# Head masks packed four to a 32-bit word, the raw float adjacency used as both mask operand and fp8 matmul weight, and one shared slot semaphore for both rings

A Trainium2 kernel in raw Bass, reviewed for correctness before it was run.

## The reference

~~~python
import numpy as np
import jax
import jax.numpy as jnp
def _softmax(x, axis=-1):
    return jax.nn.softmax(x, axis=axis)
def _gelu(x):
    return jax.nn.gelu(x, approximate=True)
def _silu(x):
    return jax.nn.silu(x)
def _sigmoid(x):
    return jax.nn.sigmoid(x)
def _layernorm(x, axis=-1, eps=1e-05):
    m = jnp.mean(x, axis=axis, keepdims=True)
    v = jnp.var(x, axis=axis, keepdims=True)
    return (x - m) / jnp.sqrt(v + eps)
def _scatter_add(tgt, idx, src, axis=0):
    return tgt.at[idx].add(src)
def _segment_sum(src, seg, n):
    return jax.ops.segment_sum(src, seg, n)
kernel_name = 'mk_adj_resnorm_d1_adj_r2_348090'
def setup_inputs(seed: int=0):
    np.random.seed(seed)
    _w = jnp.asarray
    def _rec_inputs():
        import jax
        import jax.numpy as jnp
        _gk = jax.random.key(seed)
        x = -9.806e-05 + 1 * jax.random.normal(jax.random.fold_in(_gk, 1), (8192, 128), jnp.float32)
        _w = (1.0 + jnp.arange(8192, dtype=jnp.float32)) ** (-0.5)
        _w = _w / _w.mean()
        _pij = jnp.clip(0.00195312 * _w[:, None] * _w[None, :], 0.0, 1.0)
        _a = jax.random.uniform(jax.random.fold_in(_gk, 2), (8192, 8192)) < _pij
        _a = jnp.logical_or(_a, jnp.eye(8192, dtype=bool))
        _af = _a.astype(jnp.float32)
        adj = _af
        return (x, adj)
    x, adj = _rec_inputs()
    def _L0_gnn_setup():
        import jax, jax.numpy as jnp
        import numpy as np
        N, F_IN, HEADS, F_OUT = (2048, 128, 4, 32)
        DENSITY = 0.05
        key = jax.random.key(seed)
        k_x, k_adj, k_w, k_as, k_ad, k_b = jax.random.split(key, 6)
        x = jax.random.normal(k_x, (N, F_IN), dtype=jnp.float32)
        adj = (jax.random.uniform(k_adj, (N, N)) < DENSITY).astype(jnp.float32)
        adj = jnp.maximum(adj, jnp.eye(N, dtype=jnp.float32))
        weight = jax.random.normal(k_w, (HEADS * F_OUT, F_IN), dtype=jnp.float32) * 0.1
        att_src = jax.random.normal(k_as, (1, HEADS, F_OUT), dtype=jnp.float32) * 0.1
        att_dst = jax.random.normal(k_ad, (1, HEADS, F_OUT), dtype=jnp.float32) * 0.1
        bias = jax.random.normal(k_b, (HEADS * F_OUT,), dtype=jnp.float32) * 0.1
        return {'x': x, 'adj_matrix': adj, 'weight': weight, 'att_src': att_src, 'att_dst': att_dst, 'bias': bias}
    _L0_gnn_all = _L0_gnn_setup()
    _L0_gnn_in = {k: v for k, v in _L0_gnn_all.items() if k in ('weight', 'att_src', 'att_dst', 'bias')}
    del _L0_gnn_all
    return {'x': x, 'adj': adj, 'L0_gnn_weight': _L0_gnn_in['weight'], 'L0_gnn_att_src': _L0_gnn_in['att_src'], 'L0_gnn_att_dst': _L0_gnn_in['att_dst'], 'L0_gnn_bias': _L0_gnn_in['bias']}
def reference(x, adj, L0_gnn_weight, L0_gnn_att_src, L0_gnn_att_dst, L0_gnn_bias):
    import jax
    import jax.numpy as jnp
    def _L0_gnn_ref(x, adj_matrix, weight, att_src, att_dst, bias):
        import jax, jax.numpy as jnp
        import numpy as np
        N, F_IN, HEADS, F_OUT = (2048, 128, 4, 32)
        DENSITY = 0.05
        n = x.shape[0]
        heads = att_src.shape[1]
        f_out = weight.shape[0] // heads
        h_prime = (x @ weight.T).reshape(n, heads, f_out)
        alpha_src = jnp.sum(h_prime * att_src, axis=-1)
        alpha_dst = jnp.sum(h_prime * att_dst, axis=-1)
        C = alpha_src[None, :, :] + alpha_dst[:, None, :]
        adj_t = adj_matrix.T[..., None]
        tau = adj_t * jnp.exp(jnp.maximum(0.2 * C, C))
        tau_sum = jnp.sum(tau, axis=1, keepdims=True)
        att_weights = tau / tau_sum
        z = jnp.einsum('mnh,nhf->mhf', adj_t * att_weights, h_prime)
        return z.reshape(n, heads * f_out) + bias
    x = _layernorm(x + _L0_gnn_ref(x, adj, L0_gnn_weight, L0_gnn_att_src, L0_gnn_att_dst, L0_gnn_bias), axis=-1)
    return x
_drawn_inputs = setup_inputs
def setup_inputs(seed=0):
    import zlib
    import numpy as np
    out = dict(_drawn_inputs(seed))
    spreads = {}
    factors = {}
    for name, (base, spread) in spreads.items():
        noise = np.random.default_rng([zlib.crc32(name.encode()), seed]).standard_normal(out[name].shape)
        drawn = base * np.exp(spread * noise) if base else spread * noise
        out[name] = jnp.asarray(drawn.astype(out[name].dtype))
    for name, factor in factors.items():
        out[name] = (out[name] * factor).astype(out[name].dtype)
    return out
~~~

## The kernel before

This version passed the check below.

~~~python
from contextlib import ExitStack
import concourse.bass as bass
from concourse import mybir
ALU = mybir.AluOpType
ACT = mybir.ActivationFunctionType
AX = mybir.AxisListType
F32 = mybir.dt.float32
F16 = mybir.dt.float16
F8 = mybir.dt.float8e4
U8 = mybir.dt.uint8
I32 = mybir.dt.int32
P = 128
ONE8 = 56.0
STEEP = 2.0 ** 30
FEATURE_SCALE = 2.0 ** 13
REST_SCALE = 2.0 ** 11
LEAK = 0.2
EPS = 1e-5
JG = 4
MASK_RING = 4
ADJ_RING = 4
TPB = 4
IB = TPB * P
ACT_SHARE = (9, 9)
def gat_resnorm(nc, x, adj, weight, att_src, att_dst, bias, out):
    N, K = x.shape
    HEADS, FO = att_src.shape[1], att_src.shape[2]
    HF = HEADS * FO
    NT = N // P
    NB = N // IB
    NG = NT // JG
    V = FO + 1
    SPAN = 4 * V
    HALF = 2 * V
    assert K == P and HF == P and N % IB == 0 and NT % JG == 0 and NG % MASK_RING == 0 and NG % ADJ_RING == 0
    assert NB % 2 == 0 and 3 * SPAN <= 512 and NT // TPB == NB
    XC = NT // ADJ_RING
    dT_dram = nc.dram_tensor("dT_scratch", (HEADS, N), F32).ap()
    with ExitStack() as ctx:
        def sb(name, shape, dt=F32):
            return ctx.enter_context(nc.sbuf_tensor(name, shape, dt))
        def sem(name):
            return ctx.enter_context(nc.semaphore(name))
        ps = ctx.enter_context(nc.psum_tensor("ps", [P, 8, 512], F32))
        feat = sb("feat", [P, NT, HEADS, SPAN], F16)
        adj_f = sb("adj_f", [P, ADJ_RING, JG * IB])
        masks = sb("masks", [P, MASK_RING, JG * HEADS * IB // 4])
        adj8 = sb("adj8", [P, MASK_RING, JG * IB // 4])
        d_rows = sb("d_rows", [P, 2, HEADS * IB])
        s_neg = sb("s_neg", [P, NT, HEADS])
        s_steep = sb("s_steep", [P, NT, HEADS])
        q_all = sb("q_all", [P, NT, HEADS])
        head_size = sb("head_size", [P, HEADS])
        rest = sb("rest", [P, TPB, 12, V])
        sums = sb("sums", [P, TPB, 12, V])
        tail_part = sb("tail_part", [P, TPB, HEADS, V])
        main_part = sb("main_part", [P, TPB, HEADS, V])
        inv_den = sb("inv_den", [P, TPB, HEADS])
        xb = sb("xb", [P, TPB, HF])
        y = sb("y", [P, TPB, HF])
        y_out = sb("y_out", [P, TPB, HF])
        stats = sb("stats", [P, TPB, 6])
        mean_var = sb("mean_var", [P, TPB, 2])
        var_eps = sb("var_eps", [P, TPB])
        rstd = sb("rstd", [P, TPB])
        minus_half = sb("minus_half", [P, TPB])
        bias_rows = sb("bias_rows", [P, HF])
        ident = sb("ident", [P, P])
        ones = sb("ones", [8, P])
        w_nat = sb("w_nat", [P, K])
        att = sb("att", [P, 2])
        head_mask = sb("head_mask", [P, HEADS])
        att_cols = sb("att_cols", [P, 8])
        w_ext = sb("w_ext", [P, HF + 8])
        xT = sb("xT", [P, 2, 512])
        dT_stage = sb("dT_stage", [HEADS, 2, 512])
        sd = sb("sd", [P, NT, 8])
        part_max = sb("part_max", [P, 8])
        row_max = sb("row_max", [8, 1])
        diag_max = sb("diag_max", [8, 8])
        glob = sb("glob", [P, 8])
        inv_size = sb("inv_size", [P, HEADS])
        s_rel = sb("s_rel", [P, NT, HEADS])
        d_rel = sb("d_rel", [P, NT, HEADS])
        wgt = sb("wgt", [P, 2, NT, HEADS])
        wgt_n = sb("wgt_n", [P, 2, NT, HEADS])
        val = d_rows
        xs = adj_f[:, :, :].rearrange("p r (t k) -> p (r t) k", k=K)
        hp = masks[:, :, :].rearrange("p r (t k) -> p (r t) k", k=HF)
        adj_v = adj_f[:, :, :].rearrange("p r (j n) -> p r j n", j=JG)
        m_u8 = masks[:, :, :].bitcast(U8).rearrange("p r (j h n) -> p r j h n", j=JG, h=HEADS)
        m_f8 = masks[:, :, :].bitcast(F8).rearrange("p r (j h n) -> p r j h n", j=JG, h=HEADS)
        m_w = masks[:, :, :].bitcast(I32).rearrange("p r (j h n) -> p r j h n", j=JG, h=HEADS)
        a_u8 = adj8[:, :, :].bitcast(U8)
        a_f8 = adj8[:, :, :].bitcast(F8).rearrange("p r (j n) -> p r j n", j=JG)
        a_w = adj8[:, :, :].bitcast(I32).rearrange("p r (j a n) -> p r j a n", j=JG, a=1)
        d_v = d_rows[:, :, :].rearrange("p b (h n) -> p b h n", h=HEADS)
        by_part = sums[:, :, 0:8, :].rearrange("p t (h q) v -> p t h q v", q=2)
        w_in = sem("w_in")
        x_in = [sem(f"x_in{r}") for r in range(ADJ_RING)]
        consts = sem("consts")
        wt_psum = sem("wt_psum")
        w_ready = sem("w_ready")
        xT_psum = sem("xT_psum")
        xT_sbuf = sem("xT_sbuf")
        proj_psum = sem("proj_psum")
        h_copied = sem("h_copied")
        sd_copied = sem("sd_copied")
        dT_copied = sem("dT_copied")
        dT_out = [sem("dT_out0"), sem("dT_out1")]
        prep = sem("prep")
        max_psum = sem("max_psum")
        exps = sem("exps")
        val_ready = sem("val_ready")
        high_done = sem("high_done")
        val_rest = sem("val_rest")
        rest_done = sem("rest_done")
        den_done = sem("den_done")
        adj_in = [sem(f"adj_in{r}") for r in range(ADJ_RING)]
        adj_used = sem("adj_used")
        d_in = [sem("d_in0"), sem("d_in1")]
        d_used_v = sem("d_used_v")
        d_used_s = sem("d_used_s")
        cmp_s = sem("cmp_s")
        cmp_v = sem("cmp_v")
        masks_ready = sem("masks_ready")
        mask_free = sem("mask_free")
        tile_done = sem("tile_done")
        rest_copied = sem("rest_copied")
        psum_free = sem("psum_free")
        epi = sem("epi")
        xb_in = sem("xb_in")
        xb_ready = sem("xb_ready")
        y_ready = sem("y_ready")
        mv_ready = sem("mv_ready")
        rstd_step = sem("rstd_step")
        norm_done = sem("norm_done")
        stored = sem("stored")
        def chunks(q):
            return slice(q * 16, q * 16 + 16)
        block = ctx.enter_context(nc.Block())
        @block.sync
        def _(sp):
            sp.dma_start(w_nat[:, :], weight).then_inc(w_in, 16)
            with nc.allow_non_contiguous_dma(reason="two columns of 128 values"):
                sp.dma_start(att[:, 0:1], att_src.rearrange("a h (f o) -> (a h f) o", o=1)).then_inc(w_in, 16)
                sp.dma_start(att[:, 1:2], att_dst.rearrange("a h (f o) -> (a h f) o", o=1)).then_inc(w_in, 16)
            sp.dma_start(bias_rows[:, :], bias.rearrange("(a n) -> a n", a=1).to_broadcast([P, HF])).then_inc(w_in, 16)
            for r in range(ADJ_RING):
                sp.dma_start(xs[:, r * XC:(r + 1) * XC, :],
                             x[r * XC * P:(r + 1) * XC * P, :].rearrange("(t p) k -> p t k", p=P)).then_inc(x_in[r], 16)
            for c in range(NT // 4):
                sp.wait_ge(dT_copied, c + 1)
                if c >= 2:
                    sp.wait_ge(dT_out[c % 2], 16 * (c // 2))
                sp.dma_start(dT_dram[:, c * 512:(c + 1) * 512], dT_stage[:, c % 2, :]).then_inc(dT_out[c % 2], 16)
            def load_d(b, parity):
                sp.dma_start(d_v[:, parity, :, :],
                             dT_dram[:, bass.ds(b * IB, IB)].rearrange("(a h) n -> a h n", a=1)
                             .to_broadcast([P, HEADS, IB])).then_inc(d_in[parity], 16)
            def load_xb(b):
                sp.dma_start(xb[:, :, :], x[bass.ds(b * IB, IB), :].rearrange("(t p) k -> p t k", p=P)).then_inc(xb_in, 16)
            def store(b):
                sp.dma_start(out[bass.ds(b * IB, IB), :].rearrange("(t p) k -> p t k", p=P), y_out[:, :, :]).then_inc(stored, 16)
            sp.wait_ge(dT_out[0], 16 * (NT // 8))
            sp.wait_ge(dT_out[1], 16 * (NT // 8))
            sp.wait_ge(rest_done, 8)
            load_d(0, 0)
            def block_loads(b, parity, first=False, last=False):
                for g in range(NG):
                    r = g % ADJ_RING
                    if first and g < ADJ_RING:
                        sp.wait_ge(xT_psum, (g + 1) * XC // 4)
                    else:
                        sp.wait_ge(adj_used, b * NG + (g - ADJ_RING + 1))
                    sp.dma_start(adj_v[:, r, :, :],
                                 adj[g * JG * P:(g + 1) * JG * P, bass.ds(b * IB, IB)]
                                 .rearrange("(j p) n -> p j n", p=P)).then_inc(adj_in[r], 16)
                    if g == NG // 2:
                        if not first:
                            sp.wait_ge(norm_done, b)
                            store(b - 1)
                        load_xb(b)
                        if not last:
                            if not first:
                                sp.wait_ge(d_used_v, b)
                                sp.wait_ge(d_used_s, b)
                            load_d(b + 1, 1 - parity)
            block_loads(0, 0, first=True)
            block_loads(1, 1)
            with sp.Fori(1, NB // 2 - 1) as pair:
                block_loads(pair * 2, 0)
                block_loads(pair * 2 + 1, 1)
            block_loads(NB - 2, 0)
            block_loads(NB - 1, 1, last=True)
            sp.wait_ge(norm_done, NB)
            store(NB - 1)
            sp.wait_ge(stored, 16 * NB)
        @block.gpsimd
        def _(gp):
            gp.memset(ident[:, :], 0.0).then_inc(consts, 1)
            gp.memset(head_mask[:, :], 0.0).then_inc(consts, 1)
            gp.memset(ones[:, :], 1.0).then_inc(consts, 1)
            gp.memset(minus_half[:, :], -0.5).then_inc(consts, 1)
            gp.wait_ge(consts, 4)
            gp.affine_select(out=ident[:, :], in_=ident[:, :], compare_op=ALU.not_equal, fill=1.0,
                             base=0, pattern=[[-1, P]], channel_multiplier=1).then_inc(consts, 1)
            gp.affine_select(out=head_mask[:, :], in_=head_mask[:, :], compare_op=ALU.is_gt, fill=1.0,
                             base=0, pattern=[[FO, HEADS]], channel_multiplier=-1).then_inc(consts, 1)
            gp.wait_ge(consts, 6)
            gp.affine_select(out=head_mask[:, :], in_=head_mask[:, :], compare_op=ALU.is_gt, fill=0.0,
                             base=FO, pattern=[[FO, HEADS]], channel_multiplier=-1).then_inc(consts, 1)
            def per_block(b):
                gp.wait_ge(xb_in, b * 16 + 16)
                gp.tensor_tensor(xb[:, :, :], xb[:, :, :],
                                 bias_rows[:, :].rearrange("p (a n) -> p a n", a=1).to_broadcast([P, TPB, HF]),
                                 ALU.add).then_inc(xb_ready, 1)
                gp.wait_ge(mv_ready, b + 1)
                gp.nop(nofuse=True)
                gp.tensor_scalar(var_eps[:, :], mean_var[:, :, 1], EPS, 1.0, ALU.add, ALU.mult).then_inc(rstd_step, 1)
                gp.wait_ge(rstd_step, b * 2 + 1)
                gp.tensor_tensor(rstd[:, :], var_eps[:, :], minus_half[:, :], ALU.pow).then_inc(rstd_step, 1)
            gp.wait_ge(w_in, 64)
            with gp.Fori(0, NB) as b:
                per_block(b)
        @block.tensor
        def _(pe):
            pe.wait_ge(w_in, 64)
            pe.wait_ge(consts, 5)
            pe.transpose(ps[:, 0, 0:P], w_nat[:, :], ident[:, :]).then_inc(wt_psum, 1)
            pe.wait_ge(w_ready, 1)
            pe.matmul(ps[:, 1, 0:8], w_nat[:, :], att_cols[:, :], start=True, stop=True).then_inc(wt_psum, 1)
            pe.wait_ge(w_ready, 3)
            def turn(c):
                bank = 4 * (c % 2)
                if c % 4 == 0:
                    pe.wait_ge(x_in[c // 4], 16)
                if c >= 2:
                    pe.wait_ge(xT_sbuf, c - 1)
                for t in range(4):
                    mm = pe.transpose(ps[:, bank, t * P:(t + 1) * P], xs[:, 4 * c + t, :], ident[:, :])
                mm.then_inc(xT_psum, 1)
            turn(0)
            for c in range(NT // 4):
                if c + 1 < NT // 4:
                    turn(c + 1)
                bank, half = 4 * (c % 2), c % 2
                pe.wait_ge(xT_sbuf, c + 1)
                if c >= 2:
                    pe.wait_ge(h_copied, c - 1)
                    pe.wait_ge(sd_copied, c - 1)
                    pe.wait_ge(dT_copied, c - 1)
                for t in range(4):
                    tile = xT[:, half, t * P:(t + 1) * P]
                    pe.matmul(ps[:, bank + 1, t * P:(t + 1) * P], tile, w_ext[:, 0:HF], start=True, stop=True)
                    pe.matmul(ps[:, bank + 2, t * 8:(t + 1) * 8], tile, w_ext[:, HF:HF + 8], start=True, stop=True)
                pe.matmul(ps[0:HEADS, bank + 3, :], w_ext[:, HF + 4:HF + 8], xT[:, half, :],
                          start=True, stop=True).then_inc(proj_psum, 1)
            pe.wait_ge(prep, 4)
            pe.transpose(ps[0:8, 0, 0:P], part_max[:, :], ident[:, :]).then_inc(max_psum, 1)
            pe.wait_ge(prep, 6)
            pe.matmul(ps[:, 4, 0:8], ones[:, :], diag_max[:, :], start=True, stop=True).then_inc(max_psum, 1)
            pe.wait_ge(prep, 7)
            pe.wait_ge(h_copied, NT // 4)
            pe.wait_ge(rest_done, 8)
            pe.wait_ge(den_done, 6)
            pe.sem_inc(mask_free, MASK_RING)
            with pe.Fori(0, NB) as b:
                for g in range(NG):
                    slot = g % MASK_RING
                    pe.wait_ge(masks_ready, b * NG + (g + 1))
                    pe.nop(nofuse=True)
                    for t in range(TPB):
                        if g == 0:
                            pe.wait_ge(psum_free, b * TPB + (t + 1))
                            pe.nop(nofuse=True)
                        cols = slice(t * P, (t + 1) * P)
                        for j in range(JG):
                            jt = g * JG + j
                            first, last = jt == 0, jt == NT - 1
                            for h in range(3):
                                pe.matmul(ps[:, 2 * t, h * SPAN:(h + 1) * SPAN], m_f8[:, slot, j, h, cols],
                                          feat[:, jt, h, :], start=first and h == 0, stop=last and h == 2,
                                          skip_group_check=True)
                            pe.matmul(ps[:, 2 * t + 1, 0:SPAN], m_f8[:, slot, j, 3, cols],
                                      feat[:, jt, 3, :], start=first, stop=False, skip_group_check=True)
                            mm = pe.matmul(ps[:, 2 * t + 1, SPAN:SPAN + HEADS * HALF], a_f8[:, slot, j, cols],
                                           feat[:, jt, :, HALF:SPAN], start=False, stop=last, skip_group_check=True)
                        if g == NG - 1:
                            mm.then_inc(tile_done, 1)
                        elif t == TPB - 1:
                            mm.then_inc(mask_free, 1)
                    if g == NG - 1:
                        pe.wait_ge(tile_done, b * TPB + TPB)
                        pe.sem_inc(mask_free, 1)
        @block.scalar
        def _(act):
            for c in range(NT // 4):
                act.wait_ge(proj_psum, c + 1)
                act.activation(hp[:, 4 * c:4 * c + 4, :], ps[:, 4 * (c % 2) + 1, :].rearrange("p (t k) -> p t k", t=4),
                               ACT.Copy).then_inc(h_copied, 1)
            act.wait_ge(prep, 9)
            act.activation(wgt[:, 0, :, :], s_rel[:, :, :], ACT.Exp).then_inc(exps, 1)
            act.activation(wgt[:, 1, :, :], s_rel[:, :, :], ACT.Exp, scale=LEAK).then_inc(exps, 1)
            act.activation(q_all[:, :, :], d_rel[:, :, :], ACT.Exp, scale=1.0 - LEAK).then_inc(exps, 1)
            for n in range(8):
                q, part = n // 2, n % 2
                v = val[:, part, :].rearrange("p (t h f) -> p t h f", t=16, h=HEADS)
                act.wait_ge(val_ready, n + 1)
                act.activation(feat[:, chunks(q), :, part * HALF:part * HALF + FO], v, ACT.Copy).then_inc(high_done, 1)
                act.wait_ge(val_rest, n + 1)
                act.activation(feat[:, chunks(q), :, part * HALF + V:part * HALF + V + FO], v, ACT.Copy,
                               scale=REST_SCALE).then_inc(rest_done, 1)
            def compare(b, parity, g):
                slot = g % MASK_RING
                act.wait_ge(mask_free, b * NG + (g + 1))
                if g == 0:
                    act.wait_ge(d_in[parity], (b - parity) * 8 + 16)
                act.nop(nofuse=True)
                for n in range(ACT_SHARE[g % 2]):
                    j, h = n // HEADS, n % HEADS
                    jt = g * JG + j
                    op = act.activation(m_f8[:, slot, j, h, :], d_v[:, parity, h, :], ACT.Sigmoid,
                                        scale=STEEP, bias=s_steep[:, jt, h:h + 1], saturate=False)
                op.then_inc(cmp_s, 1)
                if g == NG - 1:
                    act.wait_ge(cmp_s, b * NG + NG)
                    act.sem_inc(d_used_s, 1)
            def copy_rest(b):
                for t in range(TPB):
                    act.wait_ge(tile_done, b * TPB + (t + 1))
                    if t == 0:
                        act.wait_ge(psum_free, b * TPB + TPB)
                    for bank in range(2):
                        op = act.activation(rest[:, t, 6 * bank:6 * bank + 6, :],
                                            ps[:, 2 * t + bank, 0:12 * V].rearrange("p (q l v) -> p q l v", l=2, v=V)[:, :, 1, :],
                                            ACT.Copy, scale=1.0 / REST_SCALE)
                    op.then_inc(rest_copied, 1)
            def rotated(b, parity, last=False):
                for g in range(2, NG):
                    compare(b, parity, g)
                if not last:
                    compare(b + 1, 1 - parity, 0)
                copy_rest(b)
                if not last:
                    compare(b + 1, 1 - parity, 1)
            act.preload_act_table(ACT.Sigmoid)
            compare(0, 0, 0)
            compare(0, 0, 1)
            with act.Fori(0, NB // 2 - 1) as pair:
                rotated(pair * 2, 0)
                rotated(pair * 2 + 1, 1)
            rotated(NB - 2, 0)
            rotated(NB - 1, 1, last=True)
        @block.vector
        def _(dve):
            dve.wait_ge(w_in, 64)
            dve.wait_ge(consts, 7)
            dve.tensor_scalar(att_cols[:, 0:HEADS], head_mask[:, :], att[:, 0:1], None, ALU.mult)
            dve.tensor_scalar(att_cols[:, HEADS:8], head_mask[:, :], att[:, 1:2], None, ALU.mult).then_inc(w_ready, 1)
            dve.wait_ge(wt_psum, 1)
            dve.tensor_copy(w_ext[:, 0:HF], ps[:, 0, 0:P]).then_inc(w_ready, 1)
            dve.wait_ge(wt_psum, 2)
            dve.tensor_copy(w_ext[:, HF:HF + 8], ps[:, 1, 0:8]).then_inc(w_ready, 1)
            for c in range(NT // 4 + 1):
                bank, half = 4 * (c % 2), c % 2
                if c < NT // 4:
                    dve.wait_ge(xT_psum, c + 1)
                    if c >= 2:
                        dve.wait_ge(proj_psum, c - 1)
                    dve.tensor_copy(xT[:, half, :], ps[:, bank, :]).then_inc(xT_sbuf, 1)
                if c >= 1:
                    e = c - 1
                    bank, half = 4 * (e % 2), e % 2
                    dve.wait_ge(proj_psum, e + 1)
                    dve.tensor_copy(sd[:, 4 * e:4 * e + 4, :],
                                    ps[:, bank + 2, 0:32].rearrange("p (t k) -> p t k", t=4)).then_inc(sd_copied, 1)
                    if e >= 2:
                        dve.wait_ge(dT_out[half], 16 * (e // 2))
                    dve.tensor_copy(dT_stage[:, half, :], ps[0:HEADS, bank + 3, :]).then_inc(dT_copied, 1)
            dve.wait_ge(sd_copied, NT // 4)
            dve.wait_ge(h_copied, NT // 4)
            for h in range(HEADS):
                dve.tensor_reduce(part_max[:, h:h + 1], hp[:, :, h * FO:(h + 1) * FO], AX.XY, ALU.max,
                                  apply_absolute_value=True).then_inc(prep, 1) if h < 3 else \
                    dve.tensor_reduce(part_max[:, h:h + 1], hp[:, :, h * FO:(h + 1) * FO], AX.XY, ALU.max,
                                      apply_absolute_value=True)
            dve.tensor_reduce(part_max[:, HEADS:8], sd[:, :, 0:HEADS].rearrange("p t h -> p h t"), AX.X,
                              ALU.max).then_inc(prep, 1)
            dve.wait_ge(max_psum, 1)
            dve.tensor_reduce(row_max[:, :], ps[0:8, 0, 0:P], AX.X, ALU.max).then_inc(prep, 1)
            dve.wait_ge(prep, 5)
            dve.tensor_scalar(diag_max[:, :], ident[0:8, 0:8], row_max[:, 0:1], None, ALU.mult).then_inc(prep, 1)
            dve.wait_ge(max_psum, 2)
            dve.tensor_copy(glob[:, :], ps[:, 4, 0:8]).then_inc(prep, 1)
            dve.wait_ge(prep, 7)
            dve.tensor_tensor(s_rel[:, :, :], sd[:, :, 0:HEADS],
                              glob[:, HEADS:8].rearrange("p (a h) -> p a h", a=1).to_broadcast([P, NT, HEADS]),
                              ALU.subtract).then_inc(prep, 1)
            dve.tensor_tensor(d_rel[:, :, :], sd[:, :, HEADS:8],
                              glob[:, HEADS:8].rearrange("p (a h) -> p a h", a=1).to_broadcast([P, NT, HEADS]),
                              ALU.add).then_inc(prep, 1)
            dve.tensor_scalar(head_size[:, :], glob[:, 0:HEADS], 1e-30, None, ALU.max).then_inc(prep, 1)
            dve.tensor_scalar(s_neg[:, :, :], sd[:, :, 0:HEADS], -1.0, None, ALU.mult).then_inc(prep, 1)
            dve.tensor_scalar(s_steep[:, :, :], sd[:, :, 0:HEADS], STEEP, None, ALU.mult).then_inc(prep, 1)
            dve.wait_ge(prep, 10)
            dve.reciprocal(inv_size[:, :], head_size[:, :]).then_inc(prep, 1)
            dve.wait_ge(exps, 2)
            dve.tensor_scalar(wgt[:, :, :, :], wgt[:, :, :, :], FEATURE_SCALE, None, ALU.mult).then_inc(prep, 1)
            dve.wait_ge(prep, 14)
            dve.tensor_tensor(wgt_n[:, :, :, :].rearrange("p q t h -> p (q t) h"),
                              wgt[:, :, :, :].rearrange("p q t h -> p (q t) h"),
                              inv_size[:, :].rearrange("p (a h) -> p a h", a=1).to_broadcast([P, 2 * NT, HEADS]),
                              ALU.mult).then_inc(prep, 1)
            dve.wait_ge(prep, 15)
            for part in range(2):
                dve.tensor_copy(feat[:, :, :, part * HALF + FO], wgt[:, part, :, :]).then_inc(den_done, 1)
                dve.wait_ge(den_done, 3 * part + 1)
                dve.tensor_tensor(wgt[:, part, :, :], wgt[:, part, :, :], feat[:, :, :, part * HALF + FO],
                                  ALU.subtract).then_inc(den_done, 1)
                dve.wait_ge(den_done, 3 * part + 2)
                dve.tensor_scalar(feat[:, :, :, part * HALF + V + FO], wgt[:, part, :, :], REST_SCALE, None,
                                  ALU.mult).then_inc(den_done, 1)
            for n in range(10):
                if n < 8:
                    q, part = n // 2, n % 2
                    v = val[:, part, :].rearrange("p (t f) -> p t f", f=FO)
                    if n >= 2:
                        dve.wait_ge(rest_done, n - 1)
                    dve.tensor_tensor(v, hp[:, chunks(q), :].rearrange("p t (h f) -> p (t h) f", h=HEADS),
                                      wgt_n[:, part, chunks(q), :].rearrange("p t (h o) -> p (t h) o", o=1)
                                      .to_broadcast([P, 16 * HEADS, FO]), ALU.mult).then_inc(val_ready, 1)
                if n >= 1 and n - 1 < 8:
                    q, part = (n - 1) // 2, (n - 1) % 2
                    v = val[:, part, :].rearrange("p (t h f) -> p t h f", t=16, h=HEADS)
                    dve.wait_ge(high_done, n)
                    dve.wait_ge(val_ready, n)
                    dve.tensor_tensor(v, v, feat[:, chunks(q), :, part * HALF:part * HALF + FO],
                                      ALU.subtract).then_inc(val_rest, 1)
            dve.sem_inc(psum_free, TPB)
            def masks_of(b, parity, g):
                slot, r = g % MASK_RING, g % ADJ_RING
                dve.wait_ge(mask_free, b * NG + (g + 1))
                dve.wait_ge(adj_in[r], b * (16 * NG // ADJ_RING) + 16 * (g // ADJ_RING + 1))
                dve.tensor_scalar(a_u8[:, slot, :], adj_f[:, r, :], ONE8, None, ALU.mult).then_inc(adj_used, 1)
                if g == 0:
                    dve.wait_ge(d_in[parity], (b - parity) * 8 + 16)
                for n in range(ACT_SHARE[g % 2], JG * HEADS):
                    j, h = n // HEADS, n % HEADS
                    jt = g * JG + j
                    op = dve.tensor_scalar(m_u8[:, slot, j, h, :], d_v[:, parity, h, :], s_neg[:, jt, h:h + 1], ONE8,
                                           ALU.is_gt, ALU.mult)
                op.then_inc(cmp_v, 1)
                if g == NG - 1:
                    dve.wait_ge(cmp_v, b * NG + NG)
                    dve.sem_inc(d_used_v, 1)
                dve.wait_ge(cmp_v, b * NG + (g + 1))
                dve.wait_ge(cmp_s, b * NG + (g + 1))
                dve.wait_ge(adj_used, b * NG + (g + 1))
                dve.tensor_tensor(m_w[:, slot], m_w[:, slot], a_w[:, slot].to_broadcast([P, JG, HEADS, IB // 4]),
                                  ALU.bitwise_and).then_inc(masks_ready, 1)
            EPI = 5
            def finish_sums(b):
                for t in range(TPB):
                    dve.wait_ge(rest_copied, b * TPB + (t + 1))
                    for bank in range(2):
                        op = dve.tensor_tensor(sums[:, t, 6 * bank:6 * bank + 6, :],
                                               ps[:, 2 * t + bank, 0:12 * V].rearrange("p (q l v) -> p q l v", l=2, v=V)[:, :, 0, :],
                                               rest[:, t, 6 * bank:6 * bank + 6, :], ALU.add)
                    op.then_inc(psum_free, 1)
                dve.wait_ge(psum_free, b * TPB + 2 * TPB)
                dve.tensor_tensor(tail_part[:, :, :, :], sums[:, :, 8:12, :], by_part[:, :, :, 1, :], ALU.subtract).then_inc(epi, 1)
                dve.tensor_tensor(main_part[:, :, :, :], by_part[:, :, :, 0, :],
                                  q_all[:, bass.ds(b * TPB, TPB), :].rearrange("p t (h o) -> p t h o", o=1)
                                  .to_broadcast([P, TPB, HEADS, V]), ALU.mult).then_inc(epi, 1)
                dve.wait_ge(epi, b * EPI + 2)
                dve.tensor_tensor(main_part[:, :, :, :], main_part[:, :, :, :], tail_part[:, :, :, :], ALU.add).then_inc(epi, 1)
                dve.wait_ge(epi, b * EPI + 3)
                dve.reciprocal(inv_den[:, :, :], main_part[:, :, :, FO]).then_inc(epi, 1)
                dve.wait_ge(epi, b * EPI + 4)
                dve.tensor_tensor(inv_den[:, :, :], inv_den[:, :, :],
                                  head_size[:, :].rearrange("p (a h) -> p a h", a=1).to_broadcast([P, TPB, HEADS]),
                                  ALU.mult).then_inc(epi, 1)
                dve.wait_ge(epi, b * EPI + 5)
                dve.tensor_tensor(y[:, :, :].rearrange("p t (h f) -> p t h f", h=HEADS), main_part[:, :, :, 0:FO],
                                  inv_den[:, :, :].rearrange("p t (h o) -> p t h o", o=1)
                                  .to_broadcast([P, TPB, HEADS, FO]), ALU.mult).then_inc(y_ready, 1)
                dve.wait_ge(y_ready, b * 3 + 1)
                dve.wait_ge(xb_ready, b + 1)
                dve.tensor_tensor(y[:, :, :], y[:, :, :], xb[:, :, :], ALU.add).then_inc(y_ready, 1)
                dve.wait_ge(y_ready, b * 3 + 2)
                for t in range(TPB):
                    op = dve.bn_stats(stats[:, t, :], y[:, t, :])
                op.then_inc(y_ready, 1)
                dve.wait_ge(y_ready, b * 3 + 3)
                dve.nop(nofuse=True)
                for t in range(TPB):
                    op = dve.bn_aggr(mean_var[:, t, :], stats[:, t, :])
                op.then_inc(mv_ready, 1)
            def normalise(b, first=False):
                dve.wait_ge(rstd_step, b * 2 + 2)
                if not first:
                    dve.wait_ge(stored, b * 16)
                for t in range(TPB):
                    op = dve.tensor_scalar(y_out[:, t, :], y[:, t, :], mean_var[:, t, 0:1], rstd[:, t:t + 1],
                                           ALU.subtract, ALU.mult)
                op.then_inc(norm_done, 1)
            def rotated(b, parity, first=False, last=False):
                for g in range(2, NG):
                    masks_of(b, parity, g)
                if not last:
                    masks_of(b + 1, 1 - parity, 0)
                finish_sums(b)
                if not last:
                    masks_of(b + 1, 1 - parity, 1)
                normalise(b, first)
            masks_of(0, 0, 0)
            masks_of(0, 0, 1)
            rotated(0, 0, first=True)
            rotated(1, 1)
            with dve.Fori(1, NB // 2 - 1) as pair:
                rotated(pair * 2, 0)
                rotated(pair * 2 + 1, 1)
            rotated(NB - 2, 0)
            rotated(NB - 1, 1, last=True)
_INS = ["x", "adj", "L0_gnn_weight", "L0_gnn_att_src", "L0_gnn_att_dst", "L0_gnn_bias"]
def kernel(**inputs):
    import numpy as np
    import concourse.bacc as bacc
    from concourse.bass_utils import run_bass_kernel_spmd
    nc = bacc.Bacc("TRN2", target_bir_lowering=False, num_devices=1)
    arrays, args = {}, []
    for name in _INS:
        a = np.ascontiguousarray(inputs[name])
        arrays[f"in_{name}"] = a
        args.append(nc.dram_tensor(f"in_{name}", a.shape, mybir.dt.from_np(a.dtype), kind="ExternalInput").ap())
    out = nc.dram_tensor("out_x", arrays["in_x"].shape, F32, kind="ExternalOutput").ap()
    gat_resnorm(nc, *args, out)
    r = run_bass_kernel_spmd(nc, [arrays], core_ids=[0])
    return r.results[0]["out_x"]
~~~

## The change

The change removes the separate fp8 copy of the adjacency. The four head masks of a node become the four bytes of one 32-bit word, so a single fp32 `min` against the loaded adjacency word (0.0 or 1.0) masks all heads at once. The adjacency matmul reads the top byte of the float directly, which is 1.875 in fp8, and the epilogue divides that factor out. Mask and adjacency slots now share one ring length and one release semaphore raised by TensorE, and ScalarE's share of the comparisons is rebalanced to 9 and 8.

~~~diff
--- before.py
+++ after.py
@@ -10,19 +10,19 @@
 U8 = mybir.dt.uint8
 I32 = mybir.dt.int32
 P = 128
 ONE8 = 56.0
+ADJ8 = 1.875
 STEEP = 2.0 ** 30
 FEATURE_SCALE = 2.0 ** 13
 REST_SCALE = 2.0 ** 11
 LEAK = 0.2
 EPS = 1e-5
 JG = 4
-MASK_RING = 4
-ADJ_RING = 4
+RING = 4
 TPB = 4
 IB = TPB * P
-ACT_SHARE = (9, 9)
+ACT_SHARE = (9, 8)
 def gat_resnorm(nc, x, adj, weight, att_src, att_dst, bias, out):
     N, K = x.shape
     HEADS, FO = att_src.shape[1], att_src.shape[2]
     HF = HEADS * FO
@@ -31,22 +31,21 @@
     NG = NT // JG
     V = FO + 1
     SPAN = 4 * V
     HALF = 2 * V
-    assert K == P and HF == P and N % IB == 0 and NT % JG == 0 and NG % MASK_RING == 0 and NG % ADJ_RING == 0
+    assert K == P and HF == P and N % IB == 0 and NT % JG == 0 and NG % RING == 0
     assert NB % 2 == 0 and 3 * SPAN <= 512 and NT // TPB == NB
-    XC = NT // ADJ_RING
+    XC = NT // RING
     dT_dram = nc.dram_tensor("dT_scratch", (HEADS, N), F32).ap()
     with ExitStack() as ctx:
         def sb(name, shape, dt=F32):
             return ctx.enter_context(nc.sbuf_tensor(name, shape, dt))
         def sem(name):
             return ctx.enter_context(nc.semaphore(name))
         ps = ctx.enter_context(nc.psum_tensor("ps", [P, 8, 512], F32))
         feat = sb("feat", [P, NT, HEADS, SPAN], F16)
-        adj_f = sb("adj_f", [P, ADJ_RING, JG * IB])
-        masks = sb("masks", [P, MASK_RING, JG * HEADS * IB // 4])
-        adj8 = sb("adj8", [P, MASK_RING, JG * IB // 4])
+        adj_f = sb("adj_f", [P, RING, JG * IB])
+        masks = sb("masks", [P, RING, JG * IB])
         d_rows = sb("d_rows", [P, 2, HEADS * IB])
         s_neg = sb("s_neg", [P, NT, HEADS])
         s_steep = sb("s_steep", [P, NT, HEADS])
         q_all = sb("q_all", [P, NT, HEADS])
@@ -87,18 +86,15 @@
         val = d_rows
         xs = adj_f[:, :, :].rearrange("p r (t k) -> p (r t) k", k=K)
         hp = masks[:, :, :].rearrange("p r (t k) -> p (r t) k", k=HF)
         adj_v = adj_f[:, :, :].rearrange("p r (j n) -> p r j n", j=JG)
-        m_u8 = masks[:, :, :].bitcast(U8).rearrange("p r (j h n) -> p r j h n", j=JG, h=HEADS)
-        m_f8 = masks[:, :, :].bitcast(F8).rearrange("p r (j h n) -> p r j h n", j=JG, h=HEADS)
-        m_w = masks[:, :, :].bitcast(I32).rearrange("p r (j h n) -> p r j h n", j=JG, h=HEADS)
-        a_u8 = adj8[:, :, :].bitcast(U8)
-        a_f8 = adj8[:, :, :].bitcast(F8).rearrange("p r (j n) -> p r j n", j=JG)
-        a_w = adj8[:, :, :].bitcast(I32).rearrange("p r (j a n) -> p r j a n", j=JG, a=1)
+        m_u8 = masks[:, :, :].bitcast(U8).rearrange("p r (j n h) -> p r j n h", j=JG, h=HEADS)
+        m_f8 = masks[:, :, :].bitcast(F8).rearrange("p r (j n h) -> p r j n h", j=JG, h=HEADS)
+        a_f8 = adj_f[:, :, :].bitcast(F8).rearrange("p r (j n h) -> p r j n h", j=JG, h=4)
         d_v = d_rows[:, :, :].rearrange("p b (h n) -> p b h n", h=HEADS)
         by_part = sums[:, :, 0:8, :].rearrange("p t (h q) v -> p t h q v", q=2)
         w_in = sem("w_in")
-        x_in = [sem(f"x_in{r}") for r in range(ADJ_RING)]
+        x_in = [sem(f"x_in{r}") for r in range(RING)]
         consts = sem("consts")
         wt_psum = sem("wt_psum")
         w_ready = sem("w_ready")
         xT_psum = sem("xT_psum")
@@ -115,17 +111,16 @@
         high_done = sem("high_done")
         val_rest = sem("val_rest")
         rest_done = sem("rest_done")
         den_done = sem("den_done")
-        adj_in = [sem(f"adj_in{r}") for r in range(ADJ_RING)]
-        adj_used = sem("adj_used")
+        adj_in = [sem(f"adj_in{r}") for r in range(RING)]
         d_in = [sem("d_in0"), sem("d_in1")]
         d_used_v = sem("d_used_v")
         d_used_s = sem("d_used_s")
         cmp_s = sem("cmp_s")
         cmp_v = sem("cmp_v")
         masks_ready = sem("masks_ready")
-        mask_free = sem("mask_free")
+        slot_free = sem("slot_free")
         tile_done = sem("tile_done")
         rest_copied = sem("rest_copied")
         psum_free = sem("psum_free")
         epi = sem("epi")
@@ -145,9 +140,9 @@
             with nc.allow_non_contiguous_dma(reason="two columns of 128 values"):
                 sp.dma_start(att[:, 0:1], att_src.rearrange("a h (f o) -> (a h f) o", o=1)).then_inc(w_in, 16)
                 sp.dma_start(att[:, 1:2], att_dst.rearrange("a h (f o) -> (a h f) o", o=1)).then_inc(w_in, 16)
             sp.dma_start(bias_rows[:, :], bias.rearrange("(a n) -> a n", a=1).to_broadcast([P, HF])).then_inc(w_in, 16)
-            for r in range(ADJ_RING):
+            for r in range(RING):
                 sp.dma_start(xs[:, r * XC:(r + 1) * XC, :],
                              x[r * XC * P:(r + 1) * XC * P, :].rearrange("(t p) k -> p t k", p=P)).then_inc(x_in[r], 16)
             for c in range(NT // 4):
                 sp.wait_ge(dT_copied, c + 1)
@@ -167,13 +162,13 @@
             sp.wait_ge(rest_done, 8)
             load_d(0, 0)
             def block_loads(b, parity, first=False, last=False):
                 for g in range(NG):
-                    r = g % ADJ_RING
-                    if first and g < ADJ_RING:
+                    r = g % RING
+                    if first and g < RING:
                         sp.wait_ge(xT_psum, (g + 1) * XC // 4)
                     else:
-                        sp.wait_ge(adj_used, b * NG + (g - ADJ_RING + 1))
+                        sp.wait_ge(slot_free, b * NG + (g + 1))
                     sp.dma_start(adj_v[:, r, :, :],
                                  adj[g * JG * P:(g + 1) * JG * P, bass.ds(b * IB, IB)]
                                  .rearrange("(j p) n -> p j n", p=P)).then_inc(adj_in[r], 16)
                     if g == NG // 2:
@@ -263,12 +258,12 @@
             pe.wait_ge(prep, 7)
             pe.wait_ge(h_copied, NT // 4)
             pe.wait_ge(rest_done, 8)
             pe.wait_ge(den_done, 6)
-            pe.sem_inc(mask_free, MASK_RING)
+            pe.sem_inc(slot_free, RING)
             with pe.Fori(0, NB) as b:
                 for g in range(NG):
-                    slot = g % MASK_RING
+                    slot = g % RING
                     pe.wait_ge(masks_ready, b * NG + (g + 1))
                     pe.nop(nofuse=True)
                     for t in range(TPB):
                         if g == 0:
@@ -278,22 +273,22 @@
                         for j in range(JG):
                             jt = g * JG + j
                             first, last = jt == 0, jt == NT - 1
                             for h in range(3):
-                                pe.matmul(ps[:, 2 * t, h * SPAN:(h + 1) * SPAN], m_f8[:, slot, j, h, cols],
+                                pe.matmul(ps[:, 2 * t, h * SPAN:(h + 1) * SPAN], m_f8[:, slot, j, cols, h],
                                           feat[:, jt, h, :], start=first and h == 0, stop=last and h == 2,
                                           skip_group_check=True)
-                            pe.matmul(ps[:, 2 * t + 1, 0:SPAN], m_f8[:, slot, j, 3, cols],
+                            pe.matmul(ps[:, 2 * t + 1, 0:SPAN], m_f8[:, slot, j, cols, 3],
                                       feat[:, jt, 3, :], start=first, stop=False, skip_group_check=True)
-                            mm = pe.matmul(ps[:, 2 * t + 1, SPAN:SPAN + HEADS * HALF], a_f8[:, slot, j, cols],
+                            mm = pe.matmul(ps[:, 2 * t + 1, SPAN:SPAN + HEADS * HALF], a_f8[:, slot, j, cols, 3],
                                            feat[:, jt, :, HALF:SPAN], start=False, stop=last, skip_group_check=True)
                         if g == NG - 1:
                             mm.then_inc(tile_done, 1)
                         elif t == TPB - 1:
-                            mm.then_inc(mask_free, 1)
+                            mm.then_inc(slot_free, 1)
                     if g == NG - 1:
                         pe.wait_ge(tile_done, b * TPB + TPB)
-                        pe.sem_inc(mask_free, 1)
+                        pe.sem_inc(slot_free, 1)
         @block.scalar
         def _(act):
             for c in range(NT // 4):
                 act.wait_ge(proj_psum, c + 1)
@@ -311,17 +306,17 @@
                 act.wait_ge(val_rest, n + 1)
                 act.activation(feat[:, chunks(q), :, part * HALF + V:part * HALF + V + FO], v, ACT.Copy,
                                scale=REST_SCALE).then_inc(rest_done, 1)
             def compare(b, parity, g):
-                slot = g % MASK_RING
-                act.wait_ge(mask_free, b * NG + (g + 1))
+                slot = g % RING
+                act.wait_ge(slot_free, b * NG + (g + 1))
                 if g == 0:
                     act.wait_ge(d_in[parity], (b - parity) * 8 + 16)
                 act.nop(nofuse=True)
                 for n in range(ACT_SHARE[g % 2]):
                     j, h = n // HEADS, n % HEADS
                     jt = g * JG + j
-                    op = act.activation(m_f8[:, slot, j, h, :], d_v[:, parity, h, :], ACT.Sigmoid,
+                    op = act.activation(m_f8[:, slot, j, :, h], d_v[:, parity, h, :], ACT.Sigmoid,
                                         scale=STEEP, bias=s_steep[:, jt, h:h + 1], saturate=False)
                 op.then_inc(cmp_s, 1)
                 if g == NG - 1:
                     act.wait_ge(cmp_s, b * NG + NG)
@@ -438,28 +433,25 @@
                     dve.tensor_tensor(v, v, feat[:, chunks(q), :, part * HALF:part * HALF + FO],
                                       ALU.subtract).then_inc(val_rest, 1)
             dve.sem_inc(psum_free, TPB)
             def masks_of(b, parity, g):
-                slot, r = g % MASK_RING, g % ADJ_RING
-                dve.wait_ge(mask_free, b * NG + (g + 1))
-                dve.wait_ge(adj_in[r], b * (16 * NG // ADJ_RING) + 16 * (g // ADJ_RING + 1))
-                dve.tensor_scalar(a_u8[:, slot, :], adj_f[:, r, :], ONE8, None, ALU.mult).then_inc(adj_used, 1)
+                slot = g % RING
+                dve.wait_ge(slot_free, b * NG + (g + 1))
                 if g == 0:
                     dve.wait_ge(d_in[parity], (b - parity) * 8 + 16)
                 for n in range(ACT_SHARE[g % 2], JG * HEADS):
                     j, h = n // HEADS, n % HEADS
                     jt = g * JG + j
-                    op = dve.tensor_scalar(m_u8[:, slot, j, h, :], d_v[:, parity, h, :], s_neg[:, jt, h:h + 1], ONE8,
+                    op = dve.tensor_scalar(m_u8[:, slot, j, :, h], d_v[:, parity, h, :], s_neg[:, jt, h:h + 1], ONE8,
                                            ALU.is_gt, ALU.mult)
                 op.then_inc(cmp_v, 1)
                 if g == NG - 1:
                     dve.wait_ge(cmp_v, b * NG + NG)
                     dve.sem_inc(d_used_v, 1)
                 dve.wait_ge(cmp_v, b * NG + (g + 1))
                 dve.wait_ge(cmp_s, b * NG + (g + 1))
-                dve.wait_ge(adj_used, b * NG + (g + 1))
-                dve.tensor_tensor(m_w[:, slot], m_w[:, slot], a_w[:, slot].to_broadcast([P, JG, HEADS, IB // 4]),
-                                  ALU.bitwise_and).then_inc(masks_ready, 1)
+                dve.wait_ge(adj_in[slot], b * (16 * NG // RING) + 16 * (g // RING + 1))
+                dve.tensor_tensor(masks[:, slot, :], masks[:, slot, :], adj_f[:, slot, :], ALU.min).then_inc(masks_ready, 1)
             EPI = 5
             def finish_sums(b):
                 for t in range(TPB):
                     dve.wait_ge(rest_copied, b * TPB + (t + 1))
@@ -468,9 +460,12 @@
                                                ps[:, 2 * t + bank, 0:12 * V].rearrange("p (q l v) -> p q l v", l=2, v=V)[:, :, 0, :],
                                                rest[:, t, 6 * bank:6 * bank + 6, :], ALU.add)
                     op.then_inc(psum_free, 1)
                 dve.wait_ge(psum_free, b * TPB + 2 * TPB)
-                dve.tensor_tensor(tail_part[:, :, :, :], sums[:, :, 8:12, :], by_part[:, :, :, 1, :], ALU.subtract).then_inc(epi, 1)
+                for t in range(TPB):
+                    op = dve.scalar_tensor_tensor(out=tail_part[:, t, :, :], in0=sums[:, t, 8:12, :], scalar=1.0 / ADJ8,
+                                                  in1=by_part[:, t, :, 1, :], op0=ALU.mult, op1=ALU.subtract)
+                op.then_inc(epi, 1)
                 dve.tensor_tensor(main_part[:, :, :, :], by_part[:, :, :, 0, :],
                                   q_all[:, bass.ds(b * TPB, TPB), :].rearrange("p t (h o) -> p t h o", o=1)
                                   .to_broadcast([P, TPB, HEADS, V]), ALU.mult).then_inc(epi, 1)
                 dve.wait_ge(epi, b * EPI + 2)
~~~

## The check

The check is the build for the chip, then a run in the instruction-level simulator with its race detector on. The run must end, and the outputs must be finite and agree with the reference within bounds. The ways it can end:

A. it passes
B. a data race: two accesses to the same memory (SBUF, PSUM or DRAM) that nothing orders, a PSUM bank conflict among them
C. a semaphore race: a wait that different increments can meet, or an increment or clear that is not ordered with a wait and can change what the wait sees
D. deadlock or hang: instructions wait on each other for ever, whether the build finds the cycle, the simulator stops, or the run times out
E. NaN or inf turns up in an output or on the way
F. wrong values: finite, but they differ from the reference by more than the check allows
G. a read of memory that was never written or still holds another tile's data, or an access out of bounds
H. the build refuses the kernel: no space, an operand or instruction that the hardware rules do not allow, or a check of the builder such as low-precision accumulation
I. the chip stops the program with an error

## The review, before the run

**Adjacency slots.** The DMA writes `adj_f`. VectorE reads it in the `min`, and TensorE now reads it through `a_f8`.
- The load for group g waits `slot_free >= b*NG + (g+1)`. With the initial `pe.sem_inc(slot_free, RING)` of 4, that means group g-4 has left TensorE.
- TensorE ran that group only after `masks_ready`, which follows VectorE's read. Both readers are therefore finished.
- The first four loads still wait `xT_psum`, which covers the `xs` alias.
- TensorE has no wait of its own on `adj_in`. VectorE waits `b*64 + 16*(g//4+1)` before the `min` that raises `masks_ready`, so the order carries over.

**Mask slots.** ScalarE and VectorE wait the same `slot_free` count as they did on `mask_free`. The `min` waits `cmp_v` and `cmp_s`, each raised once per group whatever the share. The `hp` alias is still guarded, because TensorE waits `rest_done` 8 before the first release.

**Semaphore counts.** TensorE alone raises `slot_free`: 4, then 16 per block, reaching 260. The last group's increment still follows the `tile_done` wait. `EPI` stays 5, since only the last of the four `scalar_tensor_tensor` calls increments `epi`. No use of the removed names remains.

**Deadlock.** Loads now follow TensorE rather than an early conversion.
- Load (b+1,0) needs TensorE through (b,12), and (b+1,1) needs (b,13). Neither needs `finish_sums(b)`.
- Load (b+1,4) needs TensorE (b+1,0), which needs `psum_free` from `finish_sums(b)`. VectorE reaches that after mask group (b+1,0), whose load is already possible.
- At g == 8 the sync queue waits `norm_done >= b`. Load (b,8) already needed TensorE group (b,4), whose masks come after `normalise(b-1)`. There is no cycle.

**Interleaved writes.** This place deserves the least trust. On even groups ScalarE takes n = 0..8, so it writes byte 0 of every word of j = 2 while VectorE writes bytes 1 to 3 of the same words, with nothing ordering them. The bytes are disjoint, so this is a race to a detector that compares bounding ranges and none to one that compares exact bytes. The passing version already had two consecutive `dT_dram[:, c*512:(c+1)*512]` stores in flight. Their row-strided ranges interleave in the same way, which suggests exact overlap checks, at least in DRAM.

**The fp32 `min`.** Mask bytes lie between 0x00 and 0x38, so a word is at most 0x38383838, positive and below 1.0. `min` with 1.0 keeps the word and `min` with 0.0 clears it. No word is NaN or negative. When head 3's byte is 0 the word is subnormal, and a flush would drop heads 0 to 2. The Trainium skill's page on DVE scalar operands and raw-bit mode describes fp32 ADD as exact on subnormals, so a flush in `min` is unlikely. Sigmoid outputs stay within 0 to 1.

**Layout.** 1.0f is 0x3F800000, so little-endian byte 3 is 0x3F, which is 1.875 in the format where 56 (0x38) is 1.0. `(j n h)` covers 4·512·4 = 8192 bytes, the slot size. The weight slices step 4 bytes, within the column-step range the Trainium skill's TensorE page gives even for fast weight load, and a 1-byte dtype may start anywhere.

**Epilogue.** `sums[:, t, 8:12, :]` times 1/1.875 minus `by_part[:, t, :, 1, :]` has matching [P, 4, V] shapes and restores the unscaled tail. The two sums no longer round identically, so a tail that should be zero holds about 1e-7 of the part-1 sum. Where the mask is set, the q-weighted main term is at least as large as the part-1 sum, so the error stays small.

**Space.** `adj8` is gone, so SBUF use drops. PSUM banks and start flags are unchanged.

A 80%, B 7%, C 1%, D 2%, E 1%, F 5%, G 1%, H 3%, I 0%.

Forecast: A

## The result

The version passed the check.

## Why

One run of the changed version is shown, and it passed with the race detector on. The earlier version passed too. Every slip named below is not run.

**Release of `adj_f`.** This buffer gained a last reader: TensorE now reads it as fp8 through `a_f8`. The load therefore waits `sp.wait_ge(slot_free, b * NG + (g + 1))`, and only TensorE raises `slot_free`. TensorE first raises it by 4, so for g ≥ 4 the count asks that group g-4 of the block has left TensorE, and for g < 4 in every block after the first, group g+12 of the block before; the first four loads wait `xT_psum` instead. TensorE starts a group only after `masks_ready`, which follows VectorE's read, so both readers are covered. Had the load kept a count raised by VectorE, as `adj_used` was, the DMA could have overwritten words that TensorE was still loading as weights.

**Arrival of `adj_f`.** TensorE has no wait of its own on `adj_in`. It is covered because `dve.wait_ge(adj_in[slot], ...)` stands before the `min` that raises `masks_ready`.

**Two engines in one word.** On even groups ScalarE writes n = 0 to 8 and VectorE n = 9 to 15. In j = 2 ScalarE writes byte 0 of each word and VectorE bytes 1 to 3, with no order between them. The bytes are disjoint, and the pass shows that the detector did not count the interleaved ranges as a conflict. The whole-word `min` is ordered behind both by `dve.wait_ge(cmp_v, b * NG + (g + 1))` and `dve.wait_ge(cmp_s, b * NG + (g + 1))`. Without the `cmp_s` wait it would race with ScalarE. The shares 9 + 7 and 8 + 8 both make 16, so every byte of a slot is rewritten in each group.

**The `min` as a mask.** The largest word is 0x38383838, about 4.4e-5, so `min` with 1.0 keeps it and `min` with 0.0 clears it. A nonzero word whose head-3 byte is 0, such as 0x00383838, is subnormal. A flush would clear heads 0 to 2 on those edges and move them from the exp(C) branch to the exp(0.2C) branch. The pass makes such a flush in the simulator unlikely, but the bounds are not printed, so this is an inference.

**The factor 1.875.** 1.0f is 0x3F800000, and its top byte 0x3F reads as 1.875 in fp8. Index 3 in `a_f8[:, slot, j, cols, 3]` selects that byte. Bytes 0 and 1 are zero and byte 2 is 0x80, a negative zero, so another index would have given a zero adjacency sum. `scalar=1.0 / ADJ8` undoes the factor on slices 8:12 only, which are the adjacency columns. Without it the tail would be wrong by 0.875 of the adjacency sum.

**Counts.** The four `scalar_tensor_tensor` calls raise `epi` once, so five increments per block still match `EPI = 5`. An increment in each call would have met `dve.wait_ge(epi, b * EPI + 2)` too early.

**Progress.** Loads now trail TensorE, but the `slot_free` waits of (b+1, 0) and (b+1, 1) ask for groups (b, 12) and (b, 13), not the epilogue of b. `normalise(b)` follows mask group (b+1, 1), whose load stands in the sync queue before the wait on `norm_done` at g == 8, so that wait closes no cycle.

The evidence does not show how close the values lie to the bounds, nor whether the change is faster.

## On a chip

The simulator pass leaves open whether ScalarE and VectorE, writing different bytes of the same SBUF word at the same time, leave each other's bytes intact on a chip; the writes follow from the code, and nothing shown settles their outcome. It also leaves open whether VectorE's fp32 `min` passes subnormal words such as 0x00383838 unchanged. The Trainium skill's page on DVE scalar operands and raw-bit mode speaks of subnormals for `ADD` on raw bit patterns and for pointer scalars in raw-bit mode, not for an fp32 `min`, so that too rests on nothing shown.

## The review in hindsight

The forecast was right. The deciding step was to follow the new reader of `adj_f`: the review tied the load wait to TensorE, "group g-4 has left TensorE", and carried the `adj_in` order through `masks_ready`. It then closed the new backpressure with named groups instead of assuming that a later release is harmless.

Two steps were thinner than the rest. "Interleaved writes" was rightly named as the place of least trust, but the support came from `dT_dram` stores, which are DRAM traffic by DMA. Two engines in one SBUF word are another case, which the review conceded with "at least in DRAM". The run settled it for the detector, not for a chip.

The step "so a flush in `min` is unlikely" carried a statement about `ADD` on raw bits over to an fp32 `min`. The conclusion held in the simulator as far as the bounds tell, but the premise does not prove it. The even-group split, the word bounds, the byte 0x3F and the `EPI` count were all worked with numbers and hold.

## What to carry to other kernels

When a conversion buffer is removed and its source is read in place, list the source's readers again and check that the release covers all of them; then retrace progress, because the producer may now trail a later engine. When several small values share one word and a float operation works on the whole word, bound every possible bit pattern, subnormals included. Byte-disjoint writes by two engines passed the race detector here, which does not settle their outcome on a chip, and the operation on the whole word still had to wait for both writers.
